# A change to a kernel

A Trainium2 kernel in raw Bass. Each change is traced through the code before it is run; then its result is given, and at the end why.

## The inputs

From the reference program:

~~~python
kernel_name = 'mk_gnn_preln_d1_gnn_r8_5a9f36'
_drawn_inputs = setup_inputs
def setup_inputs(seed: int=0):
    np.random.seed(seed)
    _w = jnp.asarray
    def _rec_inputs():
        import jax
        import jax.numpy as jnp
        _gk = jax.random.key(seed)
        x = -0.000202 + 1 * jax.random.normal(jax.random.fold_in(_gk, 1), (6250, 64), jnp.float32)
        src = jax.random.randint(jax.random.fold_in(_gk, 2), (200000,), 0, 6250, jnp.int32)
        dst = jax.random.randint(jax.random.fold_in(_gk, 3), (200000,), 0, 6250, jnp.int32)
        _o = jnp.argsort(dst, stable=True)
        src = src[_o]
        dst = dst[_o]
        return (x, src, dst)
    x, src, dst = _rec_inputs()
    def _L0_gnn_setup():
        import jax, jax.numpy as jnp
        import numpy as np
        N_NODES = 12500
        N_EDGES = 200000
        D = 64
        def _ngcf_conv(x, W1, W2, src, dst, n_nodes):
            ones = jnp.ones(src.shape[0], dtype=x.dtype)
            deg_out = jnp.clip(jax.ops.segment_sum(ones, src, num_segments=n_nodes), 1.0)
            deg_in = jnp.clip(jax.ops.segment_sum(ones, dst, num_segments=n_nodes), 1.0)
            norm = jax.lax.rsqrt(deg_out[src] * deg_in[dst])
            h_src = x[src]
            h_dst = x[dst]
            msg = (h_src @ W1 + h_src * h_dst @ W2) * norm[:, None]
            agg = jax.ops.segment_sum(msg, dst, num_segments=n_nodes)
            return x @ W1 + agg
        key = jax.random.key(seed)
        ks = jax.random.split(key, 8)
        s = 1.0 / np.sqrt(D)
        return {'x': jax.random.normal(ks[0], (N_NODES, D), dtype=jnp.float32), 'edge_src': jax.random.randint(ks[1], (N_EDGES,), 0, N_NODES, dtype=jnp.int32), 'edge_dst': jax.random.randint(ks[2], (N_EDGES,), 0, N_NODES, dtype=jnp.int32), 'W1_1': jax.random.normal(ks[3], (D, D), dtype=jnp.float32) * s, 'W2_1': jax.random.normal(ks[4], (D, D), dtype=jnp.float32) * s, 'W1_2': jax.random.normal(ks[5], (D, D), dtype=jnp.float32) * s, 'W2_2': jax.random.normal(ks[6], (D, D), dtype=jnp.float32) * s}
    _L0_gnn_all = _L0_gnn_setup()
    _L0_gnn_in = {k: v for k, v in _L0_gnn_all.items() if k in ('W1_1', 'W2_1', 'W1_2', 'W2_2')}
    del _L0_gnn_all
    return {'x': x, 'src': src, 'dst': dst, 'L0_gnn_W1_1': _L0_gnn_in['W1_1'], 'L0_gnn_W2_1': _L0_gnn_in['W2_1'], 'L0_gnn_W1_2': _L0_gnn_in['W1_2'], 'L0_gnn_W2_2': _L0_gnn_in['W2_2']}
def setup_inputs(seed=0):
    import zlib
    import numpy as np
    out = dict(_drawn_inputs(seed))
    spreads = {}
    factors = {}
    for name, (base, spread) in spreads.items():
        noise = np.random.default_rng([zlib.crc32(name.encode()), seed]).standard_normal(out[name].shape)
        drawn = base * np.exp(spread * noise) if base else spread * noise
        out[name] = jnp.asarray(drawn.astype(out[name].dtype))
    for name, factor in factors.items():
        out[name] = (out[name] * factor).astype(out[name].dtype)
    return out
~~~

## The kernel

This version passes the check below. Parts that the changes do not touch are left out, as marked.

~~~python
from contextlib import ExitStack
import numpy as np
import concourse.bass as bass
from concourse import mybir
ACT = mybir.ActivationFunctionType
ALU = mybir.AluOpType
AX = mybir.AxisListType
BF16 = mybir.dt.bfloat16
FP16 = mybir.dt.float16
FP8 = mybir.dt.float8e4
FP8E5 = mybir.dt.float8e5
F32 = mybir.dt.float32
I16 = mybir.dt.int16
I32 = mybir.dt.int32
U8 = mybir.dt.uint8
N, E, F = 6250, 200000, 64
T = 49
NP = T * 128
# ... lines 19 to 21 left out
W = 2088
GW = 168
GD = GW * D
NG = 13
WG = 17
WP = WG * 128
# ... lines 28 to 35 stand in the diff
S2E, A_LOG = 10, 9
G1S = 4096.0
NB = 3
UW = 24
BW = 8
UB = UW // BW
RES = NG - 1 - NB
EPS = 1e-05
MADE = list(range(NB, NG)) + list(range(NB))
UNITS = [(g, k) for g in MADE for k in range((GW if g < NG - 1 else W - GW * (NG - 1)) // UW)]
NU = len(UNITS)
FIRST_OF = {g: min(u for u, x in enumerate(UNITS) if x[0] == g) for g in MADE}
LAST_OF = {g: max(u for u, x in enumerate(UNITS) if x[0] == g) for g in MADE}
PARTS = ((3, 5), (5, 8), (8, 11), (11, 14), (14, 17), (0, 3))
NPART = len(PARTS)
def group_windows(g):
    return min(GW, W - g * GW)
def tiles_done(g):
    return T if g == NG - 1 else GD * (g + 1) // 128
def host_arrays(x, src, dst, w11, w21, w12, w22):
    x = np.asarray(x)
    src, dst = np.asarray(src), np.asarray(dst)
# ... lines 58 to 64 stand in the diff
    xr = np.zeros((NP, F), x.dtype)
    xr[:N] = x
    xt = np.zeros((F, NP), x.dtype)
# ... lines 68 to 75 stand in the diff
C_ID, C_Q = 0, 128
C_X = C_Q + WG
C_G = C_X + 1
C_END = C_G + NG
def constants():
    c = np.zeros((128, C_END), np.float32)
    c[:, C_ID:C_ID + 128] = np.eye(128)
    c[:, C_Q:C_Q + WG] = D * (128 * np.arange(WG)[None, :] + np.arange(128)[:, None])
    c[:, C_X] = SLOTS + np.arange(128) % (XS - SLOTS)
    c[:, C_G:C_G + NG] = GD * np.arange(NG)
    return c
class Count:
    def __init__(self, sem):
        self.sem, self.n = sem, 0
    def up(self, instruction):
        instruction.then_inc(self.sem, 1)
        self.n += 1
        return self.n
# ... lines 94 to 110 left out
def stores_before(g):
    return 0 if g == NG - 1 else sum(h < NG - 1 and h % NB == g % NB for h in MADE[:MADE.index(g)])
def parts_for(g, k0, k1):
    last = g * GW + k1 * UW - 1
    first = g * GW + k0 * UW
    return 1 + max(p for p, (a, b) in enumerate(PARTS) if any(a <= t < b for t in range(first // 128, last // 128 + 1)))
# ... lines 117 to 123 stand in the diff
    def sem(name):
        return ctx.enter_context(nc.semaphore(name))
    def scratch(name, shape, dt):
        return nc.dram_tensor(name, shape, dt, kind="Internal").ap()
    a_dram = scratch("a_dram", [NG - 1, 128, CH * GW], I32)
    dinv_dram = scratch("dinv_dram", [1, WP * D], F32)
    key_dram = scratch("key_dram", [1, WP], F32)
    top_dram = scratch("top_dram", [8, 1], F32)
# ... lines 132 to 139 stand in the diff
    wt = sb("wt", [128, 2 * F], F32)
    il = sb("il", [128, 128], BF16)
    i8 = sb("i8", [128, 3 * R8], BF16)
    ih = sb("ih", [128, 2 * T], BF16)
    idb = sb("idb", [128, 128], BF16)
    AW = 4 * CH * GW
    AB = sb("AB", [128, NB * AW], FP8)
    LAST = group_windows(NG - 1)
    S = sb("S", [128, 4 * NP + 4 * CH * LAST], FP8)
# ... lines 149 to 151 left out
    OH = sb("OH", [128, OH_BYTES], FP8)
# ... lines 153 to 162 left out
    a_t, b_t, w_t = (take_oh(2 * WP, BF16, 2) for _ in range(3))
    hi_t = take_oh(WP, BF16, 2)
    oh_at[0] = 0
    gqs = {i: take_oh(T * 2 * F, FP16, 2).rearrange("p (t f) -> p t f", f=2 * F) for i in (1, 2)}
    dinv, Yt, Ut, xo = (take_oh(2 * GD, F32, 4).rearrange("p (b d) -> p b d", b=2) for _ in range(4))
    g2_bytes = OH[:, T * 4 * F:2 * T * 4 * F]
    dst_i = g2_bytes[:, 0:4 * HC].bitcast(I32)
# ... lines 170 to 176 stand in the diff
    io = sb("io", [128, GD], FP16)
    ring = sb("ring", [128, RING, UB * CH], F32)
    xoh = sb("xoh", [128, 2, GD], FP16)
    xg = sb("xg", [128, 2, 2 * F], FP16)
    x_lo, x_hi = xoh[:, 0, 0:128].bitcast(BF16), xoh[:, 0, 128:128 + T].bitcast(BF16)
    flag_i = sb("flag_i", [1, 1], I32)
    used = [0]
    def cols(n):
        used[0] += n
        assert used[0] <= 1408
        return sm[:, used[0] - n:used[0]]
    tmp = cols(128)
# ... lines 189 to 196 stand in the diff
    r_i, r_o, r_n = cols(D * WG), cols(T), cols(T)
    bad = cols(5)
    key, key8, q8, rel8, late, dst8 = cols(WG), cols(1), cols(1), cols(1), cols(1), cols(1)
    lo8, hi8, ok8 = cols(1), cols(1), cols(1)
    top, off8 = cols(8), cols(NG)
    w8, at8, e8, q8i, lo8i, hi8i = (xi[:, j:j + 1] for j in range(6))
    mean, var = cols(T), cols(T)
    row_sums = mean
    inv, gm, s2 = cols(1), cols(1), cols(1)
    checks, looked = cols(NG), cols(GW).bitcast(U8)
    worst, total = cols(1), cols(3)
# ... lines 208 to 211 left out
    def lay_in(region, size_of):
        at[0] = 0
        def lay(n, dt, size):
            v = region[:, at[0]:at[0] + n * size].bitcast(dt)
            at[0] += n * size
            assert at[0] <= size_of
# ... lines 218 to 230 stand in the diff
    val_q = lay(PT3, BF16, 2)
    keys = AL[0:1, 0:4 * WP].bitcast(F32)
    idf = C[:, C_ID:C_ID + 128]
    q3 = C[:, C_Q:C_Q + WG]
    xc = rows[:, :, :]
# ... lines 236 to 244 stand in the diff
    s_dst, s_dv = sem("s_dst"), sem("s_dv")
    s_key = [sem(f"s_key{i}") for i in range(5)]
    s_gt = [sem(f"s_gt{i}") for i in range(3)]
    s_dinv = [sem(f"s_dinv{i}") for i in range(2)]
    s_xt = [sem(f"s_xt{i}") for i in range(2)]
    s_aw = [sem(f"s_aw{i}") for i in range(NB)]
# ... lines 251 to 272 stand in the diff
        if g == NG - 1:
            return AL
        return AB[:, (g % NB) * AW:(g % NB + 1) * AW]
    def a_words(g):
        return a_buf(g).bitcast(I32).rearrange("p (s w) -> p s w", s=CH)
# ... lines 278 to 293 left out
    def sync(e):
        def load_group(i):
# ... lines 296 to 302 left out
            e.dma_start(dinv[0:F, b, 0:n], dinv_dram[:, g * GD:g * GD + n].to_broadcast([F, n])).then_inc(s_dinv[b], 16)
            if layer == 2:
# ... lines 305 to 308 left out
                e.dma_start(xo[0:F, b, 0:mo], xt[:, g * GD:g * GD + mo]).then_inc(s_xt[b], 16)
# ... lines 310 to 313 left out
        def spill(g):
            e.wait_ge(a_a, LAST_OF[g] + 1)
            e.dma_start(a_dram[g], a_buf(g).bitcast(I32)).then_inc(s_aw[g % NB], 16)
        def reload(i):
# ... lines 318 to 320 left out
                e.wait_ge(v_chk, i + 1)
                e.wait_ge(s_aw[g % NB], 64)
            e.dma_start(a_buf(g).bitcast(I32), a_dram[g]).then_inc(s_ar[g % NB], 16)
        def store(g):
            i = AT[2, g]
# ... lines 326 to 346 stand in the diff
        e.wait_ge(v_top, 1)
        e.dma_start(top_dram.rearrange("a b -> b a"), top[0:1, :]).then_inc(s_key[3], 16)
# ... lines 349 to 355 stand in the diff
        load_group(0)
        load_group(1)
        spill(2)
        keep_features(1, 0, T, s_gt[0])
        e.wait_ge(p_a, NU)
        e.dma_start(dst_i[:, 0:1564], bass.AP(tensor=dl.tensor, offset=0, ap=[[1563, 128], [1, 1564]])).then_inc(s_dst, 16)
# ... lines 362 to 378 left out
    def gpsimd(e):
        e.iota(il[:, :], [[1, 128]], base=0, channel_multiplier=0,
               allow_small_or_imprecise_dtypes=True).then_inc(g_cst, 1)
        e.iota(ih[:, :].rearrange("p (s c) -> p s c", c=2), [[1, T], [0, 2]], base=0, channel_multiplier=0,
               allow_small_or_imprecise_dtypes=True).then_inc(g_cst, 1)
        e.iota(i8[:, 0:2 * R8].rearrange("p (s c) -> p s c", c=2), [[1, R8], [0, 2]], base=0, channel_multiplier=0,
               allow_small_or_imprecise_dtypes=True).then_inc(g_cst, 1)
# ... lines 386 to 414 stand in the diff
        e.wait_ge(v_e8, 1)
        e.indirect_dma_start(sd8[:, :], None, sd, bass.IndirectOffsetOnAxis(ap=e8, axis=0)).then_inc(g_x8[1], 16)
        e.wait_ge(s_gt[0], 16)
        e.indirect_dma_start(xg[:, 0, :], None, g_dram[0],
                             bass.IndirectOffsetOnAxis(ap=sd8[:, 0:1], axis=0)).then_inc(g_xg, 16)
        e.wait_ge(s_gt[2], 16)
        e.wait_ge(s_gt[1], 16)
        e.indirect_dma_start(xg[:, 1, :], None, g_dram[1],
                             bass.IndirectOffsetOnAxis(ap=sd8[:, 0:1], axis=0)).then_inc(g_xg, 16)
    def vector(e):
        own = Count(v_own)
        def then(instruction):
            e.wait_ge(v_own, own.up(instruction))
        def rsqrt(r, v, n, roots, last):
            s, u = tmp[:, 0:n], tmp[:, 64:64 + n]
            e.wait_ge(a_root, roots)
            then(e.reciprocal(r, s))
            then(e.tensor_tensor(u, r, r, ALU.mult))
            then(e.tensor_tensor(u, u, v, ALU.mult))
# ... lines 434 to 457 stand in the diff
            w_ = slice(w0, w1)
            rel_, valid_, wq_ = (x[:, 0:n * XS] for x in (rel, valid, wq))
            s_, val_ = s16[:, 0:n * 128], val_q[:, 0:n * 128]
            bits_ = wq_.bitcast(I16)
            e.wait_ge(a_in, p + 1)
            if p:
                e.wait_ge(p_tr, 2 * p)
            own.up(e.tensor_scalar(part16[:, 0, 0:n * 128], s_, 4, 7, ALU.logical_shift_right, ALU.bitwise_and))
            own.up(e.tensor_scalar(part16[:, 1, 0:n * 128], s_, 1, 7, ALU.logical_shift_right, ALU.bitwise_and))
            e.tensor_scalar(part16[:, 2, 0:n * 128], s_, 7, None, ALU.logical_shift_right).then_inc(v_part, 1)
            known = own.up(e.tensor_scalar(valid_, rel_, float(D), None, ALU.is_lt))
            odd = own.up(e.tensor_scalar(val_.bitcast(I16), s_, 1, None, ALU.bitwise_and))
            e.wait_ge(v_own, known)
            masked = own.up(e.scalar_tensor_tensor(rel_, rel_, 0.875, valid_, ALU.add, ALU.mult))
            e.wait_ge(v_own, odd)
            shift = own.up(e.tensor_scalar(val_, val_.bitcast(I16), 255.0 * 32, 32.0, ALU.mult, ALU.add))
            e.wait_ge(v_own, masked)
            then(e.tensor_scalar(bits_, rel_, 1024.0, 16256.0 - 896.0, ALU.mult, ALU.add))
            e.wait_ge(v_own, shift)
            e.tensor_tensor(val_.rearrange("p (w n) -> p w n", n=128), rel_.rearrange("p (w n) -> p w n", n=XS)[:, :, 0:128],
                            val_.rearrange("p (w n) -> p w n", n=128), ALU.mult).then_inc(v_tab, 1)
            then(e.tensor_tensor(bits_, bits_, valid_, ALU.mult))
            own.up(e.tensor_reduce(word[:, w_], wq_.rearrange("p (w n) -> p w n", n=XS), AX.X, ALU.add))
        def norm_mean(k):
            t0, t1 = HALVES[k]
            then(e.tensor_reduce(mean[:, t0:t1], xc[:, t0:t1, :], AX.X, ALU.add))
            then(e.tensor_scalar(mean[:, t0:t1], mean[:, t0:t1], 1.0 / F, None, ALU.mult))
        def norm_subtract(k):
            t0, t1 = HALVES[k]
            e.tensor_tensor(xc[:, t0:t1, :], xc[:, t0:t1, :], per_node(mean[:, t0:t1], t1 - t0), ALU.subtract).then_inc(v_sub, 1)
        def norm_variance(k):
            t0, t1 = HALVES[k]
            e.wait_ge(a_sq, k + 1)
            then(e.tensor_reduce(var[:, t0:t1], xsq[:, t0:t1, :], AX.X, ALU.add))
# ... lines 492 to 495 left out
        def low_factors(g, k0, k1):
            w0, n = g * GW + k0 * UW, (k1 - k0) * UW
            u_ = u_lo[:, 0:n * R8 * 2].rearrange("p (w s c) -> p w s c", s=R8, c=2)
            v_ = v_lo[:, 0:n * R8].rearrange("p (w s c) -> p w s c", s=R8 // 2, c=2)
            def of_slots(x, times):
                return x[:, 2 * w0:2 * (w0 + n)].rearrange("p (w c) -> p w c", c=2).unsqueeze(2).to_broadcast([128, n, times, 2])
            def numbers(x, times):
                return x.rearrange("p (s c) -> p s c", c=2).unsqueeze(1).to_broadcast([128, n, times, 2])
# ... lines 504 to 506 left out
            of_b = own.up(e.tensor_tensor(v_, numbers(i8[:, 2 * R8:], R8 // 2), of_slots(b_t, R8 // 2), ALU.is_equal))
            e.wait_ge(a_tr, tables - 1)
            own.up(e.tensor_tensor(u_, numbers(i8[:, 0:2 * R8], R8), of_slots(a_t, R8), ALU.is_equal))
            e.wait_ge(a_tr, tables)
            e.wait_ge(v_own, of_b)
            return own.up(e.tensor_tensor(v_, v_, of_slots(w_t, R8 // 2), ALU.mult))
        def high_one_hots(u):
            g, k = UNITS[u]
            w0 = g * GW + k * UW
# ... lines 516 to 518 left out
            e.tensor_tensor(hi_unit(u)[:, :, 0:T, :],
                            il2.unsqueeze(1).to_broadcast([128, UW // 2, T, 2]),
                            hi_t[:, w0:w0 + UW].rearrange("p (w c) -> p w c", c=2).unsqueeze(2)
                            .to_broadcast([128, UW // 2, T, 2]), ALU.is_equal).then_inc(v_oh, 1)
        def low_one_hots(u, first):
            n0 = (UNITS[u][1] - first) * UW
            e.tensor_tensor(oh_lo[:, u % 2, :].rearrange("p (w a b c) -> p w a b c", a=R8, b=R8 // 2, c=2),
                            u_lo[:, n0 * R8 * 2:(n0 + UW) * R8 * 2].rearrange("p (w a c) -> p w a c", a=R8, c=2).unsqueeze(3)
                            .to_broadcast([128, UW, R8, R8 // 2, 2]),
                            v_lo[:, n0 * R8:(n0 + UW) * R8].rearrange("p (w b c) -> p w b c", b=R8 // 2, c=2).unsqueeze(2)
                            .to_broadcast([128, UW, R8, R8 // 2, 2]), ALU.mult).then_inc(v_oh, 1)
        def digits_of(words, n, to):
            own.up(e.tensor_scalar(to[0], words, 255, None, ALU.bitwise_and))
            own.up(e.tensor_scalar(to[1], words, 8, 255, ALU.logical_shift_right, ALU.bitwise_and))
            then(e.tensor_scalar(to[2], words, 16, None, ALU.logical_shift_right))
        def degrees_in():
            d3 = deg_d.rearrange("p (w j) -> p w j", j=D)
            e.wait_ge(v_own, own.n)
            then(e.tensor_copy(word_i, word))
            digits_of(word_i, WG, [d3[:, :, j] for j in range(D)])
            then(e.tensor_tensor(total_w, d3[:, :, 0], d3[:, :, 1], ALU.add))
            e.tensor_scalar(deg_i, deg_d, 1.0, None, ALU.max).then_inc(v_degi, 1)
            e.wait_ge(v_degi, 1)
            then(e.tensor_tensor(total_w, total_w, d3[:, :, 2], ALU.add))
            own.up(e.tensor_reduce(bad[:, 1:2], total_w, AX.X, ALU.max))
            e.scalar_tensor_tensor(key, total_w, float(KM), q3, ALU.mult, ALU.add).then_inc(v_key, 1)
        def extra_windows():
            e.wait_ge(s_key[4], 16)
# ... lines 547 to 549 left out
            e.tensor_scalar(w8, q8, 1.0 / D, 0.25, ALU.mult, ALU.add).then_inc(v_w8, 1)
        def extra_edges():
            e.wait_ge(g_x8[1], 16)
            low = own.up(e.tensor_scalar(lo8i, sd8[:, 0:1], 127, None, ALU.bitwise_and))
            high = own.up(e.tensor_scalar(hi8i, sd8[:, 0:1], 7, None, ALU.logical_shift_right))
            then(e.tensor_tensor(rel8, sd8[:, 1:2], q8, ALU.subtract))
            then(e.tensor_scalar(late, rel8, float(D), float(FAR), ALU.is_ge, ALU.mult))
            own.up(e.tensor_copy(lo8, lo8i))
            own.up(e.tensor_copy(hi8, hi8i))
            own.up(e.tensor_scalar(ok8, rel8, float(D), None, ALU.is_lt))
            then(e.tensor_tensor(dst8, sd8[:, 1:2], late, ALU.add))
            e.tensor_tensor(off8, dst8.to_broadcast([128, NG]), C[:, C_G:C_G + NG], ALU.subtract).then_inc(v_off, 1)
            e.tensor_scalar(x_lo, il[:, :], lo8, None, ALU.is_equal).then_inc(v_x8, 1)
            e.tensor_scalar(x_hi, il[:, 0:T], hi8, ok8, ALU.is_equal, ALU.mult).then_inc(v_x8, 1)
        e.wait_ge(g_cst, 4)
        e.memset(oh_hi[:, 0, :].rearrange("p (w s c) -> p w s c", s=CH, c=2)[:, :, T, :], 1.0).then_inc(v_own, 1)
        own.n += 1
        e.memset(oh_hi[:, 1, :].rearrange("p (w s c) -> p w s c", s=CH, c=2)[:, :, T, :], 1.0).then_inc(v_own, 1)
        own.n += 1
# ... lines 569 to 599 stand in the diff
                e.tensor_scalar(var, var, 1.0 / F, EPS, ALU.mult, ALU.add).then_inc(v_var, 1)
            if u == 7:
                e.wait_ge(v_var, 1)
                rsqrt(r_n, var, T, 1, v_rn)
            if u == 8:
# ... lines 605 to 623 stand in the diff
                if k == k0:
                    factors, first = low_factors(g, k0, k1), k0
            e.wait_ge(v_own, max(factors, ones))
            low_one_hots(u, first)
        def degrees_out():
            e.wait_ge(p_h, NU + 1)
            then(e.tensor_reduce(hist, bank(7)[:, 0:UB * CH].rearrange("p (b s) -> p s b", b=UB)[:, 0:T, :], AX.X, ALU.add))
            then(e.tensor_scalar(digit[3], hist, BYTE, None, ALU.mult))
            digits_of(digit[3], T, digit[0:3])
            then(e.tensor_tensor(deg, digit[0], digit[1], ALU.add))
            then(e.tensor_tensor(deg, deg, digit[2], ALU.add))
# ... lines 635 to 641 left out
            then(e.tensor_scalar(u, u, -0.5, 1.5, ALU.mult, ALU.add))
# ... lines 643 to 654 left out
        def extra_one_hot(i):
# ... lines 656 to 662 left out
            e.tensor_scalar(xoh[:, i % 2, 0:n].rearrange("p (j w) -> p j w", j=D),
                            io[:, :].rearrange("p (j w) -> p j w", j=D)[:, :, 0:n // D], off8[:, g:g + 1], 1.0 / A_ONE,
                            ALU.is_equal, ALU.mult).then_inc(v_xoh, 1)
        def check_entries(g):
# ... lines 667 to 673 left out
            e.tensor_scalar(looked[:, 0:n], a_buf(g)[:, T * n:(T + 1) * n].bitcast(U8), 1.0, None, ALU.mult, ALU.max,
                            accum_out=checks[:, g:g + 1]).then_inc(v_chk, 1)
        def scale(i):
# ... lines 677 to 680 left out
            e.scalar_tensor_tensor(by_window(T_[0:F]), acc_nodes(i, 0, F), A_ONE / G1S if layer == 1 else inv[0:F],
                                   by_window(T_[0:F]), ALU.mult, ALU.add).then_inc(v_t, 1)
# ... lines 683 to 692 left out
            e.tensor_tensor(U_[0:F], T_[0:F], h[0:F], ALU.add).then_inc(v_u, 1)
            e.tensor_tensor(U_[F:128], T_[0:F], h[0:F], ALU.mult).then_inc(v_u, 1)
        def sorted_check():
            e.wait_ge(s_dst, 16)
            e.scalar_tensor_tensor(not_sorted[:, 0:1563], dst_i[:, 0:1563], 1.0, dst_i[:, 1:1564], ALU.mult, ALU.is_gt,
                                   accum_out=bad[:, 0:1]).then_inc(v_sort, 1)
        def largest_row():
            e.memset(row[:, 4:132], 1.0).then_inc(v_two, 1)
            e.wait_ge(a_g, KNOWN)
            e.tensor_reduce(gm, row_sums[:, 0:KNOWN], AX.X, ALU.max).then_inc(v_gm, 1)
        def second_scale():
            unit_ = float(1 << 23)
            e.wait_ge(p_sc, 1)
            then(e.tensor_reduce(rf[:, 0:1], bank(6)[0:1, 0:128], AX.X, ALU.max))
            then(e.tensor_scalar(ri[:, 1:2], ri[:, 0:1], 0x7F800000, None, ALU.bitwise_and))
            then(e.tensor_scalar(ri[:, 1:2], ri[:, 1:2], 20 * unit_, None, ALU.max))
            e.tensor_scalar(ri[:, 2:3], ri[:, 1:2], -1.0, (254 + S2E) * unit_, ALU.mult, ALU.add).then_inc(v_two, 1)
# ... lines 710 to 714 left out
        def add_input(g):
# ... lines 716 to 719 left out
            e.tensor_tensor(xo[0:F, b, 0:mo], proj(i)[0:F, 0:mo], xo[0:F, b, 0:mo], ALU.add).then_inc(v_o, 1)
        def flag_parts():
            e.wait_ge(v_chk, NG)
            e.wait_ge(v_sort, 1)
            own.up(e.tensor_reduce(worst, checks, AX.X, ALU.max))
            own.up(e.tensor_reduce(bad[:, 3:4], deg, AX.X, ALU.add))
            own.up(e.tensor_reduce(total[:, 2:3], hist, AX.X, ALU.max))
            e.wait_ge(a_g, T)
            then(e.tensor_reduce(gm, row_sums, AX.X, ALU.max))
            own.up(e.tensor_scalar(bad[:, 2:3], gm, s2, 60000.0, ALU.mult, ALU.is_ge))
            own.up(e.tensor_scalar(bad[:, 1:2], bad[:, 1:2], XS - 0.5, None, ALU.is_ge))
            then(e.tensor_scalar(total[0:1, 0:1], top[0:1, 7:8], (SLOTS + 1.0) * KM, None, ALU.is_ge))
            then(e.scalar_tensor_tensor(bad[:, 0:1], worst, 15.5, bad[:, 0:1], ALU.is_ge, ALU.add))
            then(e.tensor_tensor(bad[:, 0:1], bad[:, 0:1], bad[:, 1:2], ALU.add))
            then(e.tensor_tensor(bad[:, 0:1], bad[:, 0:1], bad[:, 2:3], ALU.add))
            then(e.scalar_tensor_tensor(bad[:, 0:1], total[:, 2:3], float(1 << 16), bad[:, 0:1], ALU.is_ge, ALU.add))
            e.memset(bad[:, 2:3], 1.0).then_inc(v_bad, 1)
        def flag_out():
            e.wait_ge(p_flag, 1)
            then(e.tensor_tensor(total[0:1, 0:1], total[0:1, 0:1], bank(7)[0:1, 0:1], ALU.add))
            then(e.tensor_scalar(total[0:1, 1:2], bank(7)[0:1, 1:2], float(E), None, ALU.not_equal))
            then(e.tensor_tensor(total[0:1, 0:1], total[0:1, 0:1], total[0:1, 1:2], ALU.add))
# ... lines 742 to 782 left out
        add_input(SEQ[-1])
    def scalar(e):
        def square(k):
            t0, t1 = HALVES[k]
            e.wait_ge(v_sub, k + 1)
# ... lines 788 to 805 stand in the diff
            e.wait_ge(v_part, p + 1)
            if p:
                e.wait_ge(p_tr, 2 * p)
            e.activation(part_q[:, :, 0:n], part16[:, :, 0:n], ACT.Copy).then_inc(a_part, 1)
        def table_copies(p, half):
            w0, w1 = PARTS[p]
            n = (w1 - w0) * 128
            from_ = bank(6).bitcast(BF16)
            def doubled(to, x):
                return e.activation(to[:, 2 * w0 * 128:2 * w1 * 128].rearrange("p (w c) -> p w c", c=2),
                                    from_[:, x:x + n].unsqueeze(2).to_broadcast([128, n, 2]), ACT.Copy)
            e.wait_ge(p_tr, 2 * p + half + 1)
            if half == 0:
                e.activation(hi_t[:, w0 * 128:w1 * 128], from_[:, 0:n], ACT.Copy).then_inc(a_tr, 1)
# ... lines 820 to 823 left out
        def h0_copy(job):
# ... lines 825 to 827 left out
            e.activation(hT[0:F, t0 * 128:(t0 + n) * 128], bank(6)[0:F, 0:n * 128], ACT.Copy).then_inc(a_h0, 1)
        def evict(u):
            g, k = UNITS[u]
            e.wait_ge(p_a, u + 1)
            if u >= RING:
                e.wait_ge(p_h, u - RING + 1)
            e.activation(ring[:, u % RING, :].rearrange("p (b s) -> p b s", b=UB), sums(u)[:, :, BW, :], ACT.Copy).then_inc(a_h, 1)
            if k == 0 and stores_before(g):
# ... lines 836 to 849 stand in the diff
                    key_parts(p)
                if u == KEYS_AT[p]:
                    table_copies(p, 0)
                if u == KEYS_AT[p] + 1:
                    table_copies(p, 1)
# ... lines 855 to 861 stand in the diff
                h0_copy(u - H0_AT)
            evict(u)
        def high_half(layer, i):
            t0, t1 = (FIRST_PIECES if layer == 1 else SEGMENTS)[i]
            if layer == 1:
# ... lines 867 to 870 left out
            e.activation(gqs[layer][:, t0:t1, 0:F], rows[:, t0:t1, :], ACT.Copy,
                         scale=G1S if layer == 1 else s2).then_inc(a_gq, 1)
        def second_part(i):
# ... lines 874 to 878 left out
            e.activation(by_window(Yt[0:F, b, 0:n]), acc_nodes(i, F, 128), ACT.Copy,
                         scale=A_ONE / G1S if layer == 1 else inv[F:128]).then_inc(a_y, 1)
        def relu(g):
            n = group_windows(g) * D
            e.wait_ge(p_e, g + 1)
            e.activation(hT[0:F, g * GD:g * GD + n], proj(g)[0:F, 0:n], ACT.Relu).then_inc(a_e, 1)
        def scale_rows(g):
# ... lines 886 to 889 left out
            for t in range(t0, t1):
                e.activation(rows[:, t, :], bank(5)[:, (t - t0) * F:(t - t0 + 1) * F], ACT.Copy, scale=r_o[:, t:t + 1],
                             accum_out=row_sums[:, t:t + 1]).then_inc(a_g, 1)
# ... lines 893 to 922 left out
    def tensor(e):
        def table_transposes(p, half):
            n = PARTS[p][1] - PARTS[p][0]
            to = bank(6).bitcast(BF16)
# ... lines 927 to 932 left out
            else:
                e.wait_ge(a_part, p + 1)
            for k, x in enumerate((part_q[:, 0], val_q) if half else (part_q[:, 2], part_q[:, 1])):
                for j in range(n):
                    made = e.transpose(to[:, 512 * k + 128 * j:512 * k + 128 * (j + 1)], x[:, 128 * j:128 * (j + 1)], idb[:, :])
            made.then_inc(p_tr, 1)
        def h0_transposes(job):
            t0 = 4 * job
            if job == 0:
                e.wait_ge(v_norm, 2)
                e.wait_ge(a_tr, 4 * NPART)
            if job:
                e.wait_ge(a_h0, job)
            for j in range(min(4, T - t0)):
                made = e.transpose(bank(6)[0:F, j * 128:(j + 1) * 128], rows[:, t0 + j, :], idf)
            made.then_inc(p_h0, 1)
# ... lines 949 to 956 left out
        def windows(u):
# ... lines 958 to 961 left out
            for j in range(UW):
                x = j % BW
                to = sums(u)[:, j // BW, x::BW - x, :]
                made = e.matmul(to, lhsT=oh_lo[:, u % 2, j * 64:(j + 1) * 64].bitcast(FP8E5),
                                rhs=hi[:, j // 2, :, j % 2].unsqueeze(1).to_broadcast([128, 2, CH]),
                                start=x == 0, stop=x == BW - 1, skip_group_check=True)
            made.then_inc(p_a, 1)
        table_transposes(0, 0)
        table_transposes(0, 1)
        for u in range(NU):
            for p in range(1, NPART):
                if u == KEYS_AT[p]:
                    table_transposes(p, 0)
                if u == KEYS_AT[p] + 1:
# ... lines 976 to 1002 left out
        def aggregate_extra(i):
# ... lines 1004 to 1008 left out
            e.matmul(acc(i)[:, 0:n], lhsT=xg[:, layer - 1, :], rhs=xoh[:, i % 2, 0:n], start=False, stop=True).then_inc(p_l, 1)
# ... lines 1010 to 1021 left out
        def transpose_rows(g):
# ... lines 1023 to 1026 left out
            for t in range(t0, t1):
                made = e.transpose(bank(5)[:, (t - t0) * F:(t - t0 + 1) * F], hT[0:F, t * 128:(t + 1) * 128],
                                   C[0:F, C_ID:C_ID + F])
            made.then_inc(p_g, 1)
# ... lines 1031 to 1094 left out
    s_slow, s_back, z_v, z_sub, z_sq, z_var, z_root, z_deg = (
        sem(x) for x in ("s_slow", "s_back", "z_v", "z_sub", "z_sq", "z_var", "z_root", "z_deg"))
    z_near, z_uv, z_done, z_src = sem("z_near"), sem("z_uv"), sem("z_done"), sem("z_src")
    s_feat, s_edge, s_xout = sem("s_feat"), sem("s_edge"), sem("s_xout")
    t_vg, t_vp, t_pv, t_vv = (sem(x) for x in ("t_vg", "t_vp", "t_pv", "t_vv"))
    g_msg = [sem(f"g_msg{i}") for i in range(2)]
# ... lines 1101 to 1108 left out
    sidx, didx = lay_slow(HC, I32, 4), lay_slow(HC, I32, 4)
    msg = lay_slow(FB, F32, 4)
    soh, shi = lay_slow(128, F32, 4), lay_slow(T, F32, 4)
    cidx = lay_slow(1, I32, 4)
# ... lines 1113 to 1117 left out
    dli = dlo.bitcast(I32)
    agg_i = agg[:, 0:HC].bitcast(I32)
    NF = PT * FB
# ... lines 1121 to 1125 left out
    def slow_sync(e):
        e.dma_start(rows_flat, xr).then_inc(s_x, 16)
        e.dma_start(sidx, srch).then_inc(s_edge, 16)
        e.dma_start(didx, bass.AP(tensor=dl.tensor, offset=0, ap=[[HC, 128], [1, HC]])).then_inc(s_edge, 16)
# ... lines 1130 to 1133 left out
        e.dma_start(xout, xt).then_inc(s_xout, 16)
# ... lines 1135 to 1137 left out
    def slow_gpsimd(e):
        for layer in (1, 2):
            e.wait_ge(s_feat, 16 * layer)
            with e.Fori(0, HC) as c:
                take(e, t_vg)
                e.indirect_dma_start(msg[:, 0:F], None, slow_dram,
# ... lines 1144 to 1154 left out
    def slow_tensor(e):
        def sums_of(start, stop):
            for b in range(T // PT):
                made = e.matmul(bank(b)[:, 0:NF], lhsT=soh, rhs=near[:, b * NF:(b + 1) * NF], start=start, stop=stop)
            return made
# ... lines 1160 to 1183 left out
    def slow_vector(e):
        def then(instruction):
            instruction.then_inc(t_vv, 1)
            take(e, t_vv)
        def rsqrt(r, v, roots):
# ... lines 1189 to 1193 left out
            then(e.tensor_scalar(u, u, -0.5, 1.5, ALU.mult, ALU.add))
            then(e.tensor_tensor(r, r, u, ALU.mult))
        e.wait_ge(s_x, 32)
        then(e.tensor_reduce(mean, xc, AX.X, ALU.add))
# ... lines 1198 to 1201 left out
        then(e.tensor_reduce(var, xsq_s, AX.X, ALU.add))
        e.tensor_scalar(var, var, 1.0 / F, EPS, ALU.mult, ALU.add).then_inc(z_var, 1)
# ... lines 1204 to 1229 left out
        for layer in (1, 2):
# ... lines 1231 to 1237 left out
            with e.Fori(0, HC) as c:
# ... lines 1239 to 1243 left out
                e.tensor_tensor(near3, msg.unsqueeze(1).to_broadcast([128, T, FB]),
                                shi.unsqueeze(2).to_broadcast([128, T, FB]), ALU.mult).then_inc(t_vp, 1)
# ... lines 1246 to 1256 left out
            then(e.tensor_tensor(uv[:, :, 0:F], agg3[:, :, 0:F], xc, ALU.add))
# ... lines 1258 to 1261 left out
            with e.Fori(0, T) as t:
# ... lines 1263 to 1266 left out
                if layer == 1:
                    to = rows[:, bass.ds(t, 1), :].rearrange("p a f -> p (a f)")
                    e.tensor_scalar(to, layer_out(1), 0.0, None, ALU.max).then_inc(t_vp, 1)
                else:
                    to = xout[:, bass.ds(t * 128, 128)]
                    e.tensor_tensor(to, layer_out(2), to, ALU.add).then_inc(t_vp, 1)
# ... lines 1273 to 1283 left out
    with ctx, nc.Block() as block:
        @block.vector
        def _(e):
            both_ways(e, vector, slow_vector)
        @block.scalar
        def _(e):
            both_ways(e, scalar, slow_scalar)
        @block.tensor
        def _(e):
            both_ways(e, tensor, slow_tensor)
        @block.gpsimd
        def _(e):
            both_ways(e, gpsimd, slow_gpsimd)
        @block.sync
        def _(e):
            both_ways(e, sync, slow_sync)
def kernel(x, src, dst, L0_gnn_W1_1, L0_gnn_W2_1, L0_gnn_W1_2, L0_gnn_W2_2):
# ... lines 1301 to 1307 left out
    build(nc, *args)
    r = _run(nc, [arrays], core_ids=[0])
    return np.ascontiguousarray(np.asarray(r.results[0]["out_0_dram"]).T)
~~~

## The check

Each version is built for the chip and then run in the instruction-level simulator with its race detector on. The run must end, and the outputs must be finite and agree with the reference within bounds. A version can fail by a data race, a semaphore race, a deadlock, NaN or inf, wrong values, a read of memory that it has not written, or a refusal by the build. The simulator fills memory that was never written with NaN and refuses most reads of bytes that still belong to an earlier tile.

## Change 1, to the kernel above

~~~diff
--- before.py
+++ after.py
@@ -28,8 +28,9 @@
 R8 = 8
 BYTE = 256.0
 SLOTS, XS = 128, 144
-CHUNKS, SUP = 1600, 40
-EP = CHUNKS * 128 + 256
+CHUNK = 500
+CHUNKS = E // CHUNK
+EP = 205056
 FAR = 1 << 20
 KM = 8192
 A_ONE = 512.0
@@ -58,7 +59,7 @@
     sd = np.zeros((EP, 2), np.int32)
     sd[:, 0], sd[:, 1] = np.arange(EP) % 128, FAR
     sd[:E, 0], sd[:E, 1] = src, dst
-    dl = np.full((CHUNKS, 128), FAR, np.int32)
+    dl = np.full((CHUNKS + 6, CHUNK), FAR, np.int32)
     dl.reshape(-1)[:E] = dst
     sh = np.full((128, HC), 1 << 14, np.int32)
     sh.reshape(-1)[:E] = src
@@ -68,8 +69,7 @@
     xt[:, :N] = x.T
     ws = [np.concatenate([np.asarray(a), np.asarray(b)], 0) for a, b in ((w11, w21), (w12, w22))]
     return {
-        "sd": sd, "dl": dl, "lastc": np.ascontiguousarray(dl[:, 127].reshape(SUP, SUP)),
-        "lasts": np.ascontiguousarray(dl[SUP - 1::SUP, 127].reshape(1, SUP)), "srch": sh,
+        "sd": sd, "dl": dl, "lasts": np.ascontiguousarray(dl[:CHUNKS, CHUNK - 1].reshape(1, CHUNKS)), "srch": sh,
         "xr": np.ascontiguousarray(xr.reshape(T, 128, F).transpose(1, 0, 2)).reshape(128, T * F),
         "xt": xt, "w": np.ascontiguousarray(np.concatenate(ws, 1)), "cst": constants(),
     }
@@ -117,7 +117,7 @@
 PIECES = {g: ((0, 4), (4, 7)) if g < NG - 1 else ((0, 3),) for g in MADE}
 PIECES[MADE[0]] = ((0, 2), (2, 5), (5, 7))
 PIECE = 4 * UW
-def build(nc, sd, dl, lastc, lasts, srch, xr, xt, w, cst, out):
+def build(nc, sd, dl, lasts, srch, xr, xt, w, cst, out):
     ctx = ExitStack()
     def sb(name, shape, dt):
         return ctx.enter_context(nc.sbuf_tensor(name, shape, dt))
@@ -132,8 +132,8 @@
     first_dram = scratch("first_dram", [WP, 1], I32)
     g_dram = [scratch(f"g_dram{i}", [NP, 2 * F], FP16) for i in range(2)]
     slow_dram = scratch("slow_dram", [NP, F], F32)
-    SEARCH_AT = (0, 0, 6, 14, 22, 30), (0, 0, 9, 17, 25, 33)
-    KEYS_AT = (0, 3, 13, 21, 29, 37)
+    SUMS_AT = (0, 0, 5, 13, 21, 29)
+    KEYS_AT = (0, 3, 14, 22, 30, 38)
     H0_AT = 54
     RING = 3
     C = sb("C", [128, C_END], F32)
@@ -170,7 +170,7 @@
     not_sorted = g2_bytes[:, 4 * HC:6 * HC].bitcast(BF16)
     rows = sb("rows", [128, T, F], F32)
     sm = sb("sm", [128, 1408], F32)
-    i1 = sb("i1", [128, 3, WG], I32)
+    i1 = sb("i1", [128, 2, WG], I32)
     row = sb("row", [1, 132], F32)
     xi = sb("xi", [128, 6], I32)
     sd8 = sb("sd8", [128, 2], I32)
@@ -189,8 +189,8 @@
     hist = cols(T)
     digit = [cols(T).bitcast(I32) for _ in range(4)]
     deg, deg_o = cols(T), cols(T)
-    below = [cols(WG) for _ in range(3)]
-    chunk, negative_q = cols(WG), cols(WG)
+    below = [cols(WG) for _ in range(2)]
+    negative_q, near_q, both = cols(WG), cols(WG), cols(WG)
     word, word_i, total_w = cols(WG), cols(WG).bitcast(I32), cols(WG)
     deg_d = cols(D * WG).bitcast(I32)
     deg_i = cols(D * WG)
@@ -218,13 +218,15 @@
             return v
         return lay
     lay = lay_in(S, 4 * NP + 4 * CH * LAST)
-    g_sd = lay(WG * 2 * XS, I32, 4)
-    r3 = lay(WG * 128, I32, 4)
-    r2 = lay(WG * SUP, I32, 4)
-    l_i = lay(SUP, I32, 4)
-    PT3 = 3 * 128
+    TP = 3
+    g_sd = lay(2 * TP * 2 * XS, I32, 4)
+    chunks = lay(2 * TP * CHUNK, I32, 4).rearrange("p (w n) -> p w n", n=CHUNK)
+    l_i = lay(CHUNKS, I32, 4)
+    signs = lay(TP * CHUNK, BF16, 2).rearrange("p (w n) -> p w n", n=CHUNK)
+    PT3 = TP * 128
     rel, wq = (lay(3 * XS, BF16, 2) for _ in range(2))
-    valid = xoh[:, 1, 0:3 * XS].bitcast(BF16)
+    marks = [xoh[:, j, :].bitcast(BF16) for j in range(2)]
+    valid = marks[1]
     s16 = lay(PT3, I16, 2)
     part16 = lay(3 * PT3, I16, 2).rearrange("p (k x) -> p k x", k=3)
     part_q = lay(3 * PT3, BF16, 2).rearrange("p (k x) -> p k x", k=3)
@@ -236,9 +238,7 @@
     rows_flat = rows[:, :, :].rearrange("p t f -> p (t f)")
     xsq = AB[:, 2 * AW:2 * AW + 4 * T * F].bitcast(F32).rearrange("p (t f) -> p t f", f=F)
     rf, ri = row[:, :], row[:, :].bitcast(I32)
-    r2w = r2.rearrange("p (w n) -> p w n", n=SUP)
-    r3w = r3.rearrange("p (w n) -> p w n", n=128)
-    g_sd3 = g_sd.rearrange("p (w n) -> p w n", w=WG)
+    g_sd3 = g_sd.rearrange("p (w n) -> p w n", w=2 * TP)
     gs = g_sd.rearrange("p (w n c) -> p w n c", n=XS, c=2)
     gs_16 = g_sd.bitcast(I16).rearrange("p (w n c) -> p w n c", n=XS, c=4)[:, :, 0:128, 0]
     s_last, s_cst, s_idf, s_w, s_x = (sem(f"s_{x}") for x in ("last", "cst", "idf", "w", "x"))
@@ -251,22 +251,24 @@
     s_ar = [sem(f"s_ar{i}") for i in range(NB)]
     s_out = [sem(f"s_out{i}") for i in range(2)]
     g_cst, g_xg = sem("g_cst"), sem("g_xg")
-    g_row = [[sem(f"g_row{i}{j}") for j in range(NPART)] for i in range(3)]
+    g_row = [[sem(f"g_row{i}{j}") for j in range(NPART)] for i in range(2)]
     g_x8 = [sem(f"g_x8{i}") for i in range(2)]
     v_own, v_oh, v_tab, v_part, v_neg = (sem(f"v_{x}") for x in ("own", "oh", "tab", "part", "neg"))
-    v_idx = [sem(f"v_idx{i}") for i in range(3)]
+    v_idx = [sem(f"v_idx{i}") for i in range(2)]
     v_sub, v_var, v_rn, v_norm, v_idb = (sem(f"v_{x}") for x in ("sub", "var", "rn", "norm", "idb"))
     v_key, v_top, v_w8, v_e8, v_off, v_x8 = (sem(f"v_{x}") for x in ("key", "top", "w8", "e8", "off", "x8"))
     v_degi, v_dinv, v_dego, v_dro = (sem(f"v_{x}") for x in ("degi", "dinv", "dego", "dro"))
     v_rows, v_gq, v_xoh, v_t, v_m, v_u, v_o = (sem(f"v_{x}") for x in ("rows", "gq", "xoh", "t", "m", "u", "o"))
     v_gm, v_two, v_sc, v_chk, v_sort, v_bad, v_flag = (
         sem(f"v_{x}") for x in ("gm", "two", "sc", "chk", "sort", "bad", "flag"))
-    a_in, a_part = sem("a_in"), sem("a_part")
+    a_in, a_part, a_chunk, a_below = (sem(f"a_{x}") for x in ("in", "part", "chunk", "below"))
     a_sq, a_root, a_tr, a_h0, a_h, a_a, a_gq = (sem(f"a_{x}") for x in ("sq", "root", "tr", "h0", "h", "a", "gq"))
     a_y, a_e, a_g = (sem(f"a_{x}") for x in ("y", "e", "g"))
     p_tr, p_h0, p_a, p_h, p_l = (sem(f"p_{x}") for x in ("tr", "h0", "a", "h", "l"))
     p_e, p_g, p_sc, p_flag = (sem(f"p_{x}") for x in ("e", "g", "sc", "flag"))
     ended = sem("ended")
+    def slot(p, j):
+        return TP * (p % 2) + j - PARTS[p][0]
     def per_node(x, n=T):
         return x.unsqueeze(2).to_broadcast([128, n, F])
     def a_buf(g):
@@ -326,21 +328,23 @@
             b, k, mo = i % 2, i - NG, out_n(g)
             e.wait_ge(v_o, k + 1)
             e.dma_start(out[:, g * GD:g * GD + mo], xo[0:F, b, 0:mo]).then_inc(s_out[k % 2], 16)
-        e.dma_start(l_i, lasts.to_broadcast([128, SUP])).then_inc(s_last, 16)
+        e.dma_start(l_i, lasts.to_broadcast([128, CHUNKS])).then_inc(s_last, 16)
         e.dma_start(C[:, C_Q:C_END], cst[:, C_Q:C_END]).then_inc(s_cst, 16)
         e.dma_start(rows_flat, xr).then_inc(s_x, 16)
         e.dma_start(C[:, 0:C_Q], cst[:, 0:C_Q]).then_inc(s_idf, 16)
         e.dma_start(wt[:, :], w).then_inc(s_w, 16)
-        for g in MADE[0:3]:
+        for g in MADE[0:4]:
             spill(g)
+        e.wait_ge(v_idx[1], NPART)
+        e.dma_start(first_dram.rearrange("(w q) a -> q (w a)", w=WG), i1[:, 1, :],
+                    allow_slow_non_contiguous=True).then_inc(s_key[1], 16)
+        spill(MADE[4])
         e.wait_ge(v_key, 1)
         e.dma_start(key_dram.rearrange("a (q w) -> (a q) w", w=WG), key).then_inc(s_key[0], 16)
-        e.wait_ge(v_idx[2], NPART)
-        e.dma_start(first_dram.rearrange("(w q) a -> q (w a)", w=WG), i1[:, 2, :],
-                    allow_slow_non_contiguous=True).then_inc(s_key[1], 16)
         e.wait_ge(s_key[0], 16)
         e.wait_ge(p_tr, 2 * NPART)
         e.dma_start(keys, key_dram).then_inc(s_key[2], 16)
+        spill(MADE[5])
         e.wait_ge(v_dinv, 1)
         e.dma_start(dinv_dram.rearrange("a (w q j) -> (a q) w j", w=WG, j=D),
                     r_i.rearrange("p (w j) -> p w j", j=D)).then_inc(s_dv, 16)
@@ -349,7 +353,7 @@
         e.wait_ge(s_key[3], 16)
         e.dma_start(key8, bass.AP(tensor=top_dram.tensor, offset=top_dram.offset,
                                   ap=[[1, 8], [0, 128 // 8], [1, 1]])).then_inc(s_key[4], 16)
-        for g in MADE[3:9]:
+        for g in MADE[6:9]:
             spill(g)
         spill(0)
         spill(1)
@@ -386,29 +390,29 @@
         e.iota(i8[:, 2 * R8:], [[1, R8]], base=0, channel_multiplier=0, allow_small_or_imprecise_dtypes=True).then_inc(g_cst, 1)
         e.iota(io[:, :].rearrange("p (j w) -> p j w", j=D), [[1, D], [D, GW]], base=0, channel_multiplier=0, allow_small_or_imprecise_dtypes=True).then_inc(g_cst, 1)
         def gather(k, p):
-            table, to = ((lastc, r2w), (dl, r3w), (sd, g_sd3))[k]
+            table, to = ((dl, chunks), (sd, g_sd3))[k]
             e.wait_ge(v_idx[k], p + 1)
-            for j in range(*PARTS[p]):
-                e.indirect_dma_start(to[:, j, :], None, table,
+            if p >= 2:
+                if k:
+                    e.wait_ge(a_in, p - 1)
+                else:
+                    e.wait_ge(v_idx[1], p - 1)
+            w0, w1 = PARTS[p]
+            for j in range(w0, w1):
+                e.indirect_dma_start(to[:, slot(p, j), :], None, table,
                                      bass.IndirectOffsetOnAxis(ap=i1[:, k, j:j + 1], axis=0)).then_inc(g_row[k][p], 16)
         gather(0, 0)
+        gather(0, 1)
         gather(1, 0)
-        gather(2, 0)
-        gather(0, 1)
+        gather(0, 2)
         gather(1, 1)
-        gather(0, 2)
-        gather(2, 1)
         gather(0, 3)
+        gather(1, 2)
         gather(0, 4)
+        gather(1, 3)
         gather(0, 5)
-        gather(1, 2)
-        gather(2, 2)
-        gather(1, 3)
-        gather(2, 3)
         gather(1, 4)
-        gather(2, 4)
         gather(1, 5)
-        gather(2, 5)
         e.wait_ge(v_w8, 1)
         e.wait_ge(s_key[1], 16)
         e.indirect_dma_start(at8, None, first_dram, bass.IndirectOffsetOnAxis(ap=w8, axis=0)).then_inc(g_x8[0], 16)
@@ -434,24 +438,31 @@
             then(e.tensor_scalar(u, u, -0.5, 1.5, ALU.mult, ALU.add))
             e.tensor_tensor(r, r, u, ALU.mult).then_inc(last, 1)
             e.wait_ge(last, 1)
-        levels = ((SUP, l_i.unsqueeze(1).to_broadcast([128, WG, SUP])), (SUP, r2w), (128, r3w))
-        def search(k, p):
-            n, entries = levels[k]
-            w0, w1 = PARTS[p]
+        def first_chunks():
+            for j in range(*PARTS[0]):
+                counted = own.up(e.tensor_scalar(marks[j - PARTS[0][0]][:, 0:CHUNKS], l_i, q3[:, j:j + 1], None, ALU.is_lt, ALU.add,
+                                                 accum_out=below[0][:, j:j + 1]))
+            e.wait_ge(v_own, counted)
+            w_ = slice(*PARTS[0])
+            e.tensor_copy(i1[:, 0, w_], below[0][:, w_]).then_inc(v_idx[0], 1)
+        def first_edges():
+            w0, w1 = PARTS[0]
             w_ = slice(w0, w1)
-            is_below = valid[:, 0:(w1 - w0) * n].rearrange("p (w n) -> p w n", n=n)
-            if k:
-                e.wait_ge(g_row[k - 1][p], 16 * (w1 - w0))
-            then(e.tensor_tensor(is_below, entries[:, w_, :], q3[:, w_].unsqueeze(2).to_broadcast([128, w1 - w0, n]),
-                                 ALU.is_lt))
-            then(e.tensor_reduce(below[k][:, w_], is_below, AX.X, ALU.add))
-            if k == 0:
-                e.tensor_copy(i1[:, 0, w_], below[0][:, w_]).then_inc(v_idx[0], 1)
-            elif k == 1:
-                then(e.scalar_tensor_tensor(chunk[:, w_], below[0][:, w_], float(SUP), below[1][:, w_], ALU.mult, ALU.add))
-                e.tensor_copy(i1[:, 1, w_], chunk[:, w_]).then_inc(v_idx[1], 1)
-            else:
-                e.scalar_tensor_tensor(i1[:, 2, w_], chunk[:, w_], 128.0, below[2][:, w_], ALU.mult, ALU.add).then_inc(v_idx[2], 1)
+            e.wait_ge(g_row[0][0], 16 * (w1 - w0))
+            for j in range(w0, w1):
+                counted = own.up(e.tensor_scalar(marks[j - w0][:, 0:CHUNK], chunks[:, slot(0, j), :], q3[:, j:j + 1], None, ALU.is_lt,
+                                                 ALU.add, accum_out=below[1][:, j:j + 1]))
+            e.wait_ge(v_own, counted)
+            e.scalar_tensor_tensor(i1[:, 1, w_], below[0][:, w_], float(CHUNK), below[1][:, w_], ALU.mult, ALU.add).then_inc(v_idx[1], 1)
+        def next_chunks(p):
+            w_ = slice(*PARTS[p])
+            e.wait_ge(a_chunk, p)
+            e.tensor_scalar(i1[:, 0, w_], below[0][:, w_], -0.5, 0.5 * CHUNKS, ALU.mult, ALU.add).then_inc(v_idx[0], 1)
+        def next_edges(p):
+            w_ = slice(*PARTS[p])
+            e.wait_ge(a_below, p)
+            then(e.scalar_tensor_tensor(both[:, w_], below[0][:, w_], float(CHUNK), below[1][:, w_], ALU.mult, ALU.add))
+            e.tensor_scalar(i1[:, 1, w_], both[:, w_], -0.5, 0.5 * CHUNK * (CHUNKS + 1), ALU.mult, ALU.add).then_inc(v_idx[1], 1)
         def make_keys(p):
             w0, w1 = PARTS[p]
             n = w1 - w0
@@ -569,31 +580,33 @@
         ones = own.n
         e.wait_ge(s_last, 16)
         e.wait_ge(s_cst, 16)
+        e.tensor_scalar(near_q, q3, -1.0, 0.5, ALU.mult, ALU.add).then_inc(v_neg, 1)
+        first_chunks()
         e.tensor_scalar(negative_q, q3, -1.0, None, ALU.mult).then_inc(v_neg, 1)
-        for p in range(NPART):
-            search(0, p)
-        search(1, 0)
+        next_chunks(1)
         e.wait_ge(s_x, 16)
         norm_mean(0)
+        first_edges()
         norm_mean(1)
-        search(2, 0)
+        next_chunks(2)
+        next_chunks(3)
         norm_subtract(0)
-        norm_subtract(1)
+        next_chunks(4)
         e.wait_ge(s_idf, 16)
         e.tensor_copy(idb[:, :], idf).then_inc(v_idb, 1)
-        search(1, 1)
+        next_edges(1)
         make_keys(0)
-        search(2, 1)
+        norm_subtract(1)
         factors = first = 0
         for u in range(NU):
             g, k = UNITS[u]
             for p in range(1, NPART):
-                if p > 1 and u == SEARCH_AT[0][p]:
-                    search(1, p)
-                if p > 1 and u == SEARCH_AT[1][p]:
-                    search(2, p)
+                if p > 1 and u == SUMS_AT[p] + 2:
+                    next_edges(p)
                 if u == KEYS_AT[p]:
                     make_keys(p)
+            if u == 1:
+                next_chunks(5)
             if u in (1, 2):
                 norm_variance(u - 1)
             if u == 4:
@@ -605,19 +618,19 @@
                 norm_scale(0)
             if u == 11:
                 norm_scale(1)
-            if u == 39:
+            if u == 40:
                 degrees_in()
-            if u == 43:
+            if u == 44:
                 rsqrt(r_i, deg_i, D * WG, 2, v_dinv)
-            if u == 46:
+            if u == 47:
                 e.wait_ge(s_key[2], 16)
                 e.max(top[0:1, :], keys).then_inc(v_top, 1)
-            if u == 52:
+            if u == 53:
                 extra_windows()
-            if u == 57:
+            if u == 58:
                 e.wait_ge(g_x8[0], 16)
                 e.tensor_tensor(e8, at8, C[:, C_X:C_X + 1], ALU.add).then_inc(v_e8, 1)
-            if u == 62:
+            if u == 63:
                 extra_edges()
             high_one_hots(u)
             for k0, k1 in PIECES[g]:
@@ -788,18 +801,40 @@
             e.activation(xsq[:, t0:t1, :], xc[:, t0:t1, :], ACT.Square).then_inc(a_sq, 1)
         def square_root(v, n):
             e.activation(tmp[:, 0:n], v, ACT.Sqrt).then_inc(a_root, 1)
+        def chunk_signs(p):
+            w0, w1 = PARTS[p]
+            if p == 5:
+                e.wait_ge(a_below, 1)
+            elif p > 1:
+                e.wait_ge(a_chunk, p - 1)
+            for j in range(w0, w1):
+                made = e.activation(signs[:, j - w0, 0:CHUNKS], l_i, ACT.Sign, bias=near_q[:, j:j + 1], accum_out=below[0][:, j:j + 1])
+            made.then_inc(a_chunk, 1)
+        def edge_signs(p):
+            w0, w1 = PARTS[p]
+            if p == 1:
+                e.wait_ge(a_chunk, 4)
+            elif p == 2:
+                e.wait_ge(a_chunk, 5)
+            else:
+                e.wait_ge(a_below, p - 1)
+            e.wait_ge(g_row[0][p], 16 * (w1 - w0))
+            for j in range(w0, w1):
+                made = e.activation(signs[:, j - w0, :], chunks[:, slot(p, j), :], ACT.Sign, bias=near_q[:, j:j + 1], accum_out=below[1][:, j:j + 1])
+            made.then_inc(a_below, 1)
         def key_inputs(p):
             w0, w1 = PARTS[p]
             n = w1 - w0
-            e.wait_ge(g_row[2][p], 16 * n)
+            s0 = slot(p, w0)
+            e.wait_ge(g_row[1][p], 16 * n)
             if p == 0:
-                e.wait_ge(v_neg, 1)
+                e.wait_ge(v_neg, 2)
             else:
                 e.wait_ge(v_part, p)
                 e.wait_ge(v_tab, p)
-            e.activation(s16[:, 0:n * 128].rearrange("p (w n) -> p w n", n=128), gs_16[:, w0:w1, :], ACT.Copy)
+            e.activation(s16[:, 0:n * 128].rearrange("p (w n) -> p w n", n=128), gs_16[:, s0:s0 + n, :], ACT.Copy)
             for j in range(n):
-                made = e.activation(rel[:, j * XS:(j + 1) * XS], gs[:, w0 + j, :, 1], ACT.Relu, bias=negative_q[:, w0 + j:w0 + j + 1])
+                made = e.activation(rel[:, j * XS:(j + 1) * XS], gs[:, s0 + j, :, 1], ACT.Relu, bias=negative_q[:, w0 + j:w0 + j + 1])
             made.then_inc(a_in, 1)
         def key_parts(p):
             n = (PARTS[p][1] - PARTS[p][0]) * 128
@@ -836,14 +871,22 @@
                 e.wait_ge(s_aw[g % NB], 16 * stores_before(g))
             e.activation(a_words(g)[:, :, k * UW:(k + 1) * UW].rearrange("p s (b w) -> p b s w", b=UB),
                          sums(u)[:, :, 0:BW, :].rearrange("p b x s -> p b s x"), ACT.Copy, scale=BYTE).then_inc(a_a, 1)
-        square(0)
-        square(1)
+        e.wait_ge(s_last, 16)
+        e.wait_ge(v_neg, 1)
+        for p in range(1, 5):
+            chunk_signs(p)
+        edge_signs(1)
         key_inputs(0)
         key_parts(0)
         table_copies(0, 0)
         table_copies(0, 1)
+        chunk_signs(5)
+        square(0)
+        square(1)
         for u in range(NU):
             for p in range(1, NPART):
+                if p > 1 and u == SUMS_AT[p]:
+                    edge_signs(p)
                 if u == KEYS_AT[p] - 2:
                     key_inputs(p)
                 if u == KEYS_AT[p] - 1:
@@ -855,7 +898,7 @@
             if u == 4:
                 e.wait_ge(v_var, 1)
                 square_root(var, T)
-            if u == 39:
+            if u == 40:
                 e.wait_ge(v_degi, 1)
                 square_root(deg_i, D * WG)
             if H0_AT <= u < H0_AT + 13:
~~~

### Trace

1. Hunks in order.
- Constants: `CHUNK = 500`, `CHUNKS` = 400, `EP` = 205056.
- Host: `dl` is (406, 500), `lastc` goes, `lasts` is (1, 400).
- `build` loses `lastc`. `SUMS_AT` replaces `SEARCH_AT`, and `KEYS_AT` moves.
- `i1` has 2 planes, `below` 2. `near_q` and `both` are added, `chunk` is gone.
- The layout in `S` is redone: `g_sd` and `chunks` get six slots. `signs` and `marks` are new.
- Semaphores: `g_row` and `v_idx` have 2 levels; `a_chunk` and `a_below` are new. `slot` is added.
- Sync: spills are reordered and the `first_dram` store moves earlier.
- Gpsimd: two gather levels, with waits for slot reuse.
- Vector: `first_chunks`, `first_edges`, `next_chunks`, `next_edges`; later steps move by one unit.
- Scalar: `chunk_signs`, `edge_signs`; squares move later.

2. Sizes. Old `EP` = 1600·128+256 = 205056, unchanged. The flat `dst_i` read ends at 127·1563+1563 = 200064, and `dl` holds 203000. `sm` columns: five WG before (3+1+1), five after (2+3). The dict order sd, dl, lasts, srch matches the signature.

3. Layout of `S`: capacity 4·6272+4·50·72 = 39488 (taking CH = T+1 = 50, as the memset at index T suggests). Sum: `g_sd` 6912, `chunks` to 18912, `l_i` to 20512, `signs` to 23512, `rel` to 24376, `wq` to 25240, `s16` to 26008, `part16` to 28312, `part_q` to 30616, `val_q` to 31384. It fits. `marks` views are 504 wide against 500 written, and `valid` needs 432.

4. Do the new addresses collide with `keys` (25088 to 33792)? It covers the end of `wq`, then `s16`, `part16`, `part_q` and `val_q`. The load waits for `s_key[0]`, which follows `v_key`, and `degrees_in` opens with `e.wait_ge(v_own, own.n)`, so the `wq` reduce is finished. `e.wait_ge(p_tr, 2 * NPART)` covers the transposes' reads and, behind their wait on `a_part`, the read of `part16`. Ordered.

5. Does `hT` (0 to 25088) now overwrite `rel` or `wq` too soon? `h0_copy` jobs 11 and 12 reach those bytes at units 65 and 66. Scalar gets there only after evicting unit 64 on `p_a`, whose one-hots vector made after the `own.n` wait of unit 40. That chain closes the overlap, although `a_tr` alone would not.

6. Arithmetic. Vector counts `l < q` for part 0. For the others `near_q` = 0.5−q, so Sign gives −1 for l<q and +1 otherwise, never 0 on integers. Sum s0 = 400−2c, c = 200−0.5·s0, as in `0.5 * CHUNKS`. s1 = 500−2b; 500c+b = 100250−0.5(500·s0+s1), and 0.5·500·401 = 100250. All values stay below 2^24. For q above every dst, c = 400: row 400 exists, holds FAR, b = 0, first = 200000; the `sd` rows to 200143 exist. FAR−q+0.5 is exact in fp32.

7. Operands. `tensor_scalar` with `None`, an accumulating op and fp32 `accum_out` has the same form as `check_entries`. Activation with an int32 source and a [128,1] bias is the form of `key_inputs`, and accum_out is the form of `scale_rows`. The Trainium skill ("ScalarE: Activation LUTs") says the compiler puts a table load before each function that needs one. `below` is fp32, so no low-precision sum arises.

8. Vector hazards. `first_chunks` writes `marks[0]` and `marks[1]` for j = 3, 4 and waits for `counted` before reading `below[0]`. `first_edges` does the same, and `make_keys(0)` writes `valid` only afterwards. In `next_edges`, `then` separates the write of `both` from its read.

9. `signs` reuse. Signs 1 to 4 wait on `a_chunk` ≥ p−1; `edge_signs(1)` on `a_chunk` 4; `chunk_signs(5)` on `a_below` 1; `edge_signs(2)` on `a_chunk` 5; later ones on `a_below` ≥ p−1. Each rewrite has its wait. The increment on the last of three activations covers the earlier ones, as ScalarE is strict FIFO ("PSUM — Partial Sum Buffer").

10. Slot reuse. Part p goes to slots 3·(p%2)+0..2. Gather (0,2) overwrites part 0's chunks after `v_idx[1]` ≥ 1, set past `first_edges`. Gather (0,3) needs `v_idx[1]` ≥ 2, which follows `a_below` ≥ 1. Gather (0,5) needs 4, hence `a_below` 3. Gather (1,2) needs `a_in` ≥ 1, gather (1,5) needs 4, so `key_inputs(3)` has read its slots. Consumers wait for the full 16·n on a semaphore of their own part.

11. Does `negative_q` reach scalar in time? `v_neg` is raised first by `near_q`, then by `negative_q`; `key_inputs(0)` now waits for 2. Both increments come from vector in order.

12. Start-up cycle? Scalar runs signs 1 to 4 after `v_neg` 1. `next_chunks(1)` frees gather (0,1). `first_edges` needs only gather (0,0). `edge_signs(1)` has (0,1), then `next_edges(1)` passes. `key_inputs(0)` needs (1,0), issued after `v_idx[1]` 1. `make_keys(0)` frees `key_parts(0)`. `square(1)` needs `v_sub` 2, and `norm_subtract(1)` follows `make_keys(0)` with no wait. No cycle.

13. Loop cycle? Scalar at unit 13 runs `key_parts(2)`, needing `v_part` 3 from vector's unit 14, then `edge_signs(3)`; vector waits for that only at unit 15. Vector's one-hots of unit 14 need old units freed, and scalar has evicted 12. Gather (1,3) needs vector unit 15, and `key_inputs(3)` stands at scalar unit 20. Last: `edge_signs(5)` at 29, `next_edges(5)` at 31, `key_inputs(5)` at 36, `make_keys(5)` at 38, `degrees_in` at 40 with the square root at 40.

14. Table deadlines: part 1 first at unit 5 (made at 3), part 2 at 21 (made at 14), part 3 at 35 (22), part 4 near 53 (30), part 5 at 66 (38).

15. Sync. Four spills end at `a_a` 28, then `v_idx[1]` 6 comes at vector unit 31. MADE[4] goes at 35, before group 10 needs its buffer at unit 49. MADE[5] goes at 42, before unit 56. `keys` is issued before it and vector needs it at 47. MADE[3] is stored before unit 42. The slice `MADE[6:9]` completes the set.

16. Left-out lines (the waits in `high_one_hots` and in half of `table_transposes`) are not judged. The riskiest new access is the gather into a `chunks` slot still being read, closed by `e.wait_ge(v_idx[1], p - 1)`; next is the `hT` write over `wq`, closed by the wait in `degrees_in`. No fault was found, so the forecast is a pass.

Verdict before the run: it passes the check (chance of passing: 84 in 100).

### Result

The version passed the check. It also gave the right result on a Trainium2 chip.

## Why change 1 passed

A near version failed with a data race:

~~~text
RaceCondition: Single-core race (core 0)
WRITE(xoh) without proper synchronization with prior op WRITE(xoh) which is DVE instruction #4, but this WRITE is only synchronized with DVE instructions through #0.
Prior Instruction I-58 : DVE TensorScalarPtr out=[dt.bfloat16@xoh_set+504:[[1008, 128], [1, 400]], dt.float32@sm_set+474:[[1408, 128], [1, 1]]] in=[dt.int32@S_set+4728:[[9872, 128], [1, 400]], dt.float32@C_set+131:[[159, 128], [1, 1]]] op0=AluOpType.is_lt reverse0=False op1=AluOpType.add reverse1=False apply_transpose=False is_tensor_scalar_addr=False is_scalar_tensor_tensor=False is_tensor_tensor_scan=False negate_second_output=False  update:S[v_own]++1
[cut]
~~~

From that version to this one:

~~~diff
--- before.py
+++ after.py
@@ -223,8 +223,9 @@
     chunks = lay(2 * TP * CHUNK, I32, 4).rearrange("p (w n) -> p w n", n=CHUNK)
     l_i = lay(CHUNKS, I32, 4)
-    signs = lay(CHUNK, BF16, 2)
+    signs = lay(TP * CHUNK, BF16, 2).rearrange("p (w n) -> p w n", n=CHUNK)
     PT3 = TP * 128
     rel, wq = (lay(3 * XS, BF16, 2) for _ in range(2))
-    valid = xoh[:, 1, :].bitcast(BF16)
+    marks = [xoh[:, j, :].bitcast(BF16) for j in range(2)]
+    valid = marks[1]
     s16 = lay(PT3, I16, 2)
     part16 = lay(3 * PT3, I16, 2).rearrange("p (k x) -> p k x", k=3)
@@ -440,5 +441,5 @@
         def first_chunks():
             for j in range(*PARTS[0]):
-                counted = own.up(e.tensor_scalar(valid[:, 0:CHUNKS], l_i, q3[:, j:j + 1], None, ALU.is_lt, ALU.add,
+                counted = own.up(e.tensor_scalar(marks[j - PARTS[0][0]][:, 0:CHUNKS], l_i, q3[:, j:j + 1], None, ALU.is_lt, ALU.add,
                                                  accum_out=below[0][:, j:j + 1]))
             e.wait_ge(v_own, counted)
@@ -450,5 +451,5 @@
             e.wait_ge(g_row[0][0], 16 * (w1 - w0))
             for j in range(w0, w1):
-                counted = own.up(e.tensor_scalar(valid[:, 0:CHUNK], chunks[:, slot(0, j), :], q3[:, j:j + 1], None, ALU.is_lt,
+                counted = own.up(e.tensor_scalar(marks[j - w0][:, 0:CHUNK], chunks[:, slot(0, j), :], q3[:, j:j + 1], None, ALU.is_lt,
                                                  ALU.add, accum_out=below[1][:, j:j + 1]))
             e.wait_ge(v_own, counted)
@@ -802,12 +803,23 @@
             e.activation(tmp[:, 0:n], v, ACT.Sqrt).then_inc(a_root, 1)
         def chunk_signs(p):
-            for j in range(*PARTS[p]):
-                made = e.activation(signs[:, 0:CHUNKS], l_i, ACT.Sign, bias=near_q[:, j:j + 1], accum_out=below[0][:, j:j + 1])
+            w0, w1 = PARTS[p]
+            if p == 5:
+                e.wait_ge(a_below, 1)
+            elif p > 1:
+                e.wait_ge(a_chunk, p - 1)
+            for j in range(w0, w1):
+                made = e.activation(signs[:, j - w0, 0:CHUNKS], l_i, ACT.Sign, bias=near_q[:, j:j + 1], accum_out=below[0][:, j:j + 1])
             made.then_inc(a_chunk, 1)
         def edge_signs(p):
             w0, w1 = PARTS[p]
+            if p == 1:
+                e.wait_ge(a_chunk, 4)
+            elif p == 2:
+                e.wait_ge(a_chunk, 5)
+            else:
+                e.wait_ge(a_below, p - 1)
             e.wait_ge(g_row[0][p], 16 * (w1 - w0))
             for j in range(w0, w1):
-                made = e.activation(signs, chunks[:, slot(p, j), :], ACT.Sign, bias=near_q[:, j:j + 1], accum_out=below[1][:, j:j + 1])
+                made = e.activation(signs[:, j - w0, :], chunks[:, slot(p, j), :], ACT.Sign, bias=near_q[:, j:j + 1], accum_out=below[1][:, j:j + 1])
             made.then_inc(a_below, 1)
         def key_inputs(p):
~~~

The easiest place to break is the throwaway elementwise output of each counting instruction. Only `accum_out` is wanted, but the output is still a write. In `first_chunks` the trips j = 3 and 4 now write `marks[j - PARTS[0][0]]`, two separate halves of `xoh`, and `e.wait_ge(v_own, counted)` orders both before `first_edges` rewrites them.

The near version used `valid[:, 0:CHUNKS]` for both trips. Its message fits: the prior write starts at `xoh_set+504` with 400 elements, and its scalar is at `C_set+131`, which is 128 + 3, so j = 3. The second write is likely j = 4, since the message does not print it. DVE issue order was not accepted as an order between them: the later write was synchronized only through #0.

`first_edges` had the same pattern. On ScalarE, `signs` held one row of CHUNK for every activation. It now has three, indexed by `j - w0`, and `a_chunk` or `a_below` waits stand before each reuse. No message shown covers those places, so a fault there is likely but not run.

The deciding rule comes from the message: two DVE writes to the same bytes need a wait or an explicit drain between them, or separate bytes. Whether the near version would harm a chip is not run.

The trace in hindsight. Steps 8 and 9 decided it: they found the separate `marks` halves, the wait on `counted`, and the waits before each `signs` reuse. Step 16 ranked the `chunks` gather and the `hT` write as riskiest instead.

Step 9 is false in "Signs 1 to 4 wait on `a_chunk` ≥ p−1": the code has `elif p > 1`, so only 2 to 4 do, and part 1 is the first writer of `signs`.

Steps 4 and 5 placed `keys` and `hT` by lines left out. Step 3 guessed CH = 50; the message's row of 9872 int32 words, 39488 bytes, agrees, and its offset 4728 for `l_i` matches byte 18912. The pass settles the doubts over slot reuse and start-up cycles in this build.

To carry over. When a count moves into `accum_out`, treat the discarded elementwise output as a real write: check that each instruction uses scratch of its own, or that a wait or an explicit drain orders each reuse, even on one engine.
